# A change to a kernel

A Trainium2 kernel in raw Bass. Each change is traced through the code before it is run; then its result is given, and at the end why.

## The inputs

The reference program's inputs, by name, type and shape:

~~~text
x: float32 [16, 128, 256]
ctx_1024: float32 [16, 128, 256]
mask_BxS2_ff1: float32 [16, 128]
L0_xattn_Wq: float32 [256, 256]
L0_xattn_bq: float32 [256]
L0_xattn_Wk: float32 [256, 256]
L0_xattn_bk: float32 [256]
L0_xattn_Wv: float32 [256, 256]
L0_xattn_bv: float32 [256]
L0_xattn_Wo: float32 [256, 256]
L0_xattn_bo: float32 [256]
L0_ffn_Wr: float32 [256, 8]
L0_ffn_rb: float32 [8]
L0_ffn_W1: float32 [8, 256, 512]
L0_ffn_W2: float32 [8, 512, 256]
L0_ffn_W3: float32 [8, 256, 512]
L0_ffn_Ws1: float32 [256, 512]
L0_ffn_Ws2: float32 [512, 256]
L0_ffn_Ws3: float32 [256, 512]
L1_xattn_Wq: float32 [256, 256]
L1_xattn_bq: float32 [256]
L1_xattn_Wk: float32 [256, 256]
L1_xattn_bk: float32 [256]
L1_xattn_Wv: float32 [256, 256]
L1_xattn_bv: float32 [256]
L1_xattn_Wo: float32 [256, 256]
L1_xattn_bo: float32 [256]
L1_ffn_router_weight: float32 [16, 256]
L1_ffn_e_bias: float32 [16]
L1_ffn_gate_w: float32 [16, 128, 256]
L1_ffn_up_w: float32 [16, 128, 256]
L1_ffn_down_w: float32 [16, 256, 128]
L1_ffn_sh_gate_w: float32 [256, 256]
L1_ffn_sh_up_w: float32 [256, 256]
L1_ffn_sh_down_w: float32 [256, 256]
~~~

## The kernel

This version passes the check below. Parts that the changes do not touch are left out, as marked.

~~~python
from contextlib import ExitStack
import numpy as np
import concourse.bass as bass
from concourse import mybir
B, S, D = 16, 128, 256
HEADS, HD = 16, 16
P = 128
KT = D // P
BLK = 4
NBLK = B // BLK
TOK = B * S
N = BLK * S
GRP = 4
NG = HEADS // GRP
VW = 50
RING, RINGT = 6, 3
E0, E1 = 8, 16
TOP0, TOP1 = 2, 4
UNITS = 18
EPS = 1e-5
LOGIT_SCALE = 1.0 / 16.0
ROUTE_SCALE = 2.5
TILE = 256
TILES = (TOK * TOP0 + E0 * (TILE - 1)) // TILE
XW = D + 2
SHARED = UNITS - 2
BIG = 3.3895313892515355e38
def program(nc, x, ctxT, maskrow, tab_in, ident_in, aw, ab, arow, rw, rrow, fw, sort_in, empty_in, sorted_x, summed, out):
    F32, F32R = mybir.dt.float32, mybir.dt.float32r
    F16, BF16, I32 = mybir.dt.float16, mybir.dt.bfloat16, mybir.dt.int32
    ALU, ACT = mybir.AluOpType, mybir.ActivationFunctionType
    AX = mybir.AxisListType
    ds = bass.ds
    ctx = ExitStack()
    with ctx:
        def sb(stack, name, shape, dt):
            return stack.enter_context(nc.sbuf_tensor(name, shape, dt))
        def sem(name):
            return ctx.enter_context(nc.semaphore(name))
# ... lines 40 to 55 left out
        half_col = bias_col[0][:, 8:10]
        bv_row = [sb(ctx, f"bv_row{l}", [P, D], F32) for l in range(2)]
        bo_row = [sb(ctx, f"bo_row{l}", [P, D], F32) for l in range(2)]
        NE, TOPS = [E0, E1], [TOP0, TOP1]
# ... lines 60 to 62 left out
        EW = E1 + 8
        logit = sb(ctx, "logit", [P, B, E1], F32)
        score = sb(ctx, "score", [P, B, EW], F32)
# ... lines 66 to 70 left out
        tile_to = sb(ctx, "tile_to", [P, TILES, 2], I32)
        at = ExitStack()
        ctx_raw = sb(at, "ctx_raw", [P, KT, N], F32)
        ctx_hi = sb(at, "ctx_hi", [P, KT, N], F32R)
        ctx_lo = sb(at, "ctx_lo", [P, KT, N], F32R)
        aw_hi = sb(at, "aw_hi", [P, 6, KT, D], F32R)
        aw_lo = sb(at, "aw_lo", [P, 6, KT, D], F32R)
        rope_b = sb(at, "rope_b", [P, 2, N], F32)
        qk = sb(at, "qk", [P, 2, N], F32)
        k_parts = sb(at, "k_parts", [P, 2, KT, 2, N], F32R)
        gap = sb(at, "gap", [P, 6 * 1024], F32)
        v32 = sb(at, "v32", [P, 2, 2, D], F32)
        v_parts = sb(at, "v_parts", [P, BLK, HEADS, VW], BF16)
        q_parts = sb(at, "q_parts", [P, 2, KT, N], F32R)
        probT_hi = sb(at, "probT_hi", [P, RINGT, N], F16)
        probT_lo = sb(at, "probT_lo", [P, RINGT, N], F16)
        nmax = sb(at, "nmax", [P, 2, HEADS], F32)
        rden = sb(at, "rden", [P, 2, HEADS // 2], F32)
        o_raw = sb(at, "o_raw", [P, 2, HEADS // 2, VW], F32)
        o_sb = sb(at, "o_sb", [P, BLK, HEADS, HD], F32)
        oT_hi = sb(at, "oT_hi", [P, KT, N], F32R)
        oT_lo = sb(at, "oT_lo", [P, KT, N], F32R)
        st = ExitStack()
# ... lines 94 to 112 left out
        xn_all = sb(ft, "xn_all", [P, B, XW], F32)
# ... lines 114 to 134 left out
        bank = [ctx.enter_context(nc.psum_tensor(f"bank{i}", [P, 512], F32)) for i in range(8)]
# ... lines 136 to 139 left out
        s_store = sem("s_store")
        s_set = sem("s_set")
        s_vset = sem("s_vset")
        s_rope = sem("s_rope")
        s_wsplit = [sem(f"s_route_split{l}") for l in range(2)]
        def stage_sems(names, l):
            return {n: sem(f"{n}_{l}") for n in names}
        LN = {n: sem(n) for n in ("ln_stat", "ln_var", "ln_std", "ln_rstd", "ln_xn", "ln_T", "ln_hi", "ln_lo")}
        AT = [stage_sems(["aw_in0", "aw_in1", "aw_hi", "aw_lo", "ctx_in", "ctx_hi", "ctx_lo",
                          "proj", "qk", "qkhi", "qklo", "vps", "v32", "vhi", "vones", "vres", "vmid", "vlo",
                          "score", "max", "sub", "exp", "pT", "phi", "plo", "pv", "ocopy", "oadd", "rden", "olast",
                          "o", "oT", "ohi", "olo", "wo", "xadd", "xbo"], l)
              for l in range(2)]
        FF = [stage_sems(["w_in0", "w_in1", "w_hi", "w_lo", "up", "act", "hid", "hhi", "hlo", "y", "acc",
                          "route"], l) for l in range(2)]
        RT = {n: sem(n) for n in ("rprod", "rT", "rturn", "rcopy", "rfun_in", "rfun")}
        TS = stage_sems(["const_in", "const", "pick", "rank", "idx", "scatter", "tlabel", "w_in0", "w_in1", "w_hi", "w_lo",
                         "x_in0", "x_in1", "xT", "xhi", "xlo", "up", "act", "hid", "hhi", "hlo", "down", "ycopy",
                         "y_out0", "y_out1", "add"], "tile")
        def ln_bank(m, n, k):
            return (4 if m == 2 else 0) + 2 * (n % 2) + k
        NSORT = P + E0 + E0 * E0 + TILES + 1
        PAIRS = TILES // 2
        NW = [6, 4]
        JT = [2, 1]
        V_W, O_W = [4, 2], [5, 3]
        W_ORDER = [[2, 3, 0, 1, 4, 5], [1, 2, 0, 3]]
        KV_WEIGHTS = 2
        UNIT_W = [[(2, 3), (2, 3), (0, 1), (0, 1)], [(1,), (1,), (0,), (0,)]]
        GROUPS = BLK * NG
        HALF = UNITS // 2
        STEPS = 2 * NBLK
        def step_no(it, ls):
            return it * STEPS + ls
        def tile_no(it, ls, j, J):
            return it * (STEPS * J) + (ls * J + j)
# ... lines 176 to 189 left out
            def later_constants():
                sp.wait_ge(LN["ln_lo"], 2 * NBLK)
                sp.dma_start(mask_f, maskrow.to_broadcast([P, TOK])).then_inc(s_in, 16)
                sp.dma_start(bo_row[0][:], arow[0][1:2, :].to_broadcast([P, D])).then_inc(s_in, 16)
                sp.dma_start(bias_col[1][:], ab[1]).then_inc(s_in, 16)
                sp.dma_start(bv_row[1][:], arow[1][0:1, :].to_broadcast([P, D])).then_inc(s_in, 16)
                sp.dma_start(bo_row[1][:], arow[1][1:2, :].to_broadcast([P, D])).then_inc(s_in, 16)
                for l in range(2):
                    sp.dma_start(route_w[l][:], rw[l]).then_inc(s_in, 16)
                    sp.dma_start(route_b[l][:], rrow[l].to_broadcast([P, NE[l]])).then_inc(s_in, 16)
# ... lines 200 to 237 left out
                    def tile_x(it, q):
                        j = it * 2 + q
                        if isinstance(it, int) and it == 0:
                            pass
                        else:
                            sp.wait_ge(TS["xT"], j - 1)
                        rows = sorted_x[ds(j * TILE, TILE), :] if not isinstance(it, int) else \
                            sorted_x[j * TILE:(j + 1) * TILE, :]
                        sp.dma_start(xs[:, q], rows.rearrange("(c p) d -> p c d", p=P)).then_inc(TS[f"x_in{q}"], 16)
# ... lines 247 to 264 left out
        def _(pool):
            def add_bias(m, bo, a):
                for n in range(NBLK):
                    pool.wait_ge(LN["ln_xn"], 4 * (NBLK * m + n) + 4)
                    rows = xres[:, BLK * n:BLK * (n + 1), :]
                    nc.gpsimd.tensor_tensor(rows, rows, bo[:].unsqueeze(1).to_broadcast([P, BLK, D]),
                                            ALU.add).then_inc(a["xbo"], 1)
            def split_unit(f, it, par, W):
                pool.wait_ge(f[f"w_in{par}"], it * 16 + 16)
                raw = w_raw[:, par, 0:W]
                nc.gpsimd.tensor_tensor(w_hi[par][:, 0:W], raw, zero_col[:].to_broadcast([P, W]),
                                        ALU.subtract).then_inc(f["w_hi"], 1)
                pool.wait_ge(f["w_hi"], it * 2 + par + 1)
                nc.gpsimd.tensor_tensor(w_lo[par][:, 0:W], w_raw[:, par, 0:W],
                                        w_hi[par][:, 0:W].bitcast(F32), ALU.subtract).then_inc(f["w_lo"], 1)
            def context_low(a, m):
                pool.wait_ge(a["ctx_hi"], m + 1)
                nc.gpsimd.tensor_tensor(ctx_lo[:], ctx_raw[:], ctx_hi[:].bitcast(F32),
                                        ALU.subtract).then_inc(a["ctx_lo"], 1)
            def sorting():
# ... lines 285 to 288 left out
                def tile_weights(j, h):
                    if j == 1:
                        pool.wait_ge(FF[0]["w_lo"], 2)
                    elif j > 1:
                        pool.wait_ge(TS["w_lo"], 2 * j + h - 3)
                    if j:
                        pool.wait_ge(TS["w_hi"], 2 * j + h - 1)
                    nc.gpsimd.indirect_dma_start(
                        out=w_raw4[2 * (j % 2) + h], out_offset=None, in_=fw[0].rearrange("u p c -> (u p) c"),
                        in_offset=bass.IndirectOffsetOnAxis(ap=w_idx[:, h, j:j + 1], axis=0),
                        bounds_check=2 * E0 * P - 1, oob_is_err=True).then_inc(TS[f"w_in{h}"], 16)
# ... lines 300 to 303 left out
                for r in range(2):
                    if r:
                        pool.wait_ge(TS["scatter"], 16 * B)
                    nc.gpsimd.tensor_copy(xn_all[:, :, D + 1], place_w[:, r, :]).then_inc(TS["tlabel"], 1)
                    pool.wait_ge(TS["tlabel"], r + 2)
                    for b in range(B):
# ... lines 310 to 313 left out
                def tile_labels(j):
                    number = xs[:, j % 2, :, D]
                    pool.wait_ge(TS[f"x_in{j % 2}"], 16 * (j // 2 + 1))
                    nc.gpsimd.tensor_copy(tile_w[:, j, :], xs[:, j % 2, :, D + 1]).then_inc(TS["tlabel"], 1)
                    nc.gpsimd.tensor_copy(tile_to[:, j, :], number).then_inc(TS["tlabel"], 1)
                def tile_sum(j):
                    pool.wait_ge(TS["ycopy"], j + 1)
                    pool.wait_ge(TS["tlabel"], 3 + 2 * j + 2)
                    if j:
                        pool.wait_ge(TS[f"y_out{(j - 1) % 2}"], 32 * ((j - 1) // 2 + 1))
                    for c in range(2):
                        nc.gpsimd.indirect_dma_start(
                            out=summed, out_offset=bass.IndirectOffsetOnAxis(ap=tile_to[:, j, c:c + 1], axis=0),
                            in_=y_sb[:, j % 2, c, :], in_offset=None, bounds_check=TOK + TILE, oob_is_err=True,
                            compute_op=ALU.add).then_inc(TS[f"y_out{j % 2}"], 16)
                tile_labels(0)
                for j in range(1, TILES + 3):
# ... lines 331 to 334 left out
                    if j >= 3:
                        tile_sum(j - 3)
            nc.gpsimd.memset(first_row[:], 0.0).then_inc(s_set, 1)
            nc.gpsimd.memset(eps_col[:], EPS).then_inc(s_set, 1)
            nc.gpsimd.memset(zero_col[:], 0.0).then_inc(s_set, 1)
            pool.wait_ge(s_set, 3)
            for r in range(NG):
                nc.gpsimd.memset(first_row[32 * r:32 * r + 1, :], 1.0).then_inc(s_set, 1)
            pool.wait_ge(s_set, 7)
            def split_routers():
              for l in range(2):
                nc.gpsimd.tensor_copy(route_wr[l][:, :, 0, :], route_w[l][:]).then_inc(s_wsplit[l], 1)
                pool.wait_ge(s_wsplit[l], 1)
                nc.gpsimd.tensor_tensor(route_wr[l][:, :, 1, :], route_w[l][:],
                                        route_wr[l][:, :, 0, :].bitcast(F32), ALU.subtract).then_inc(s_wsplit[l], 1)
            for l in range(2):
                a, f = AT[l], FF[l]
                def value_parts(m):
                    for h in range(2):
                        parts = v_parts[:, 2 * h:2 * h + 2].rearrange("p b h w -> p (b h) w")
                        rest = v32[:, h].rearrange("p b (h d) -> p (b h) d", h=HEADS)
                        pool.wait_ge(a["vhi"], m * 2 + (h + 1))
                        nc.gpsimd.tensor_tensor(rest, rest, parts[:, :, 0:16], ALU.subtract).then_inc(a["vres"], 1)
                        pool.wait_ge(a["vres"], m * 2 + (h + 1))
                        nc.gpsimd.tensor_tensor(parts[:, :, 18:34], rest,
                                                zero_col[:].unsqueeze(2).to_broadcast([P, 2 * HEADS, HD]),
                                                ALU.subtract).then_inc(a["vmid"], 1)
                        pool.wait_ge(a["vmid"], m * 2 + (h + 1))
                        nc.gpsimd.tensor_tensor(parts[:, :, 34:50], rest, parts[:, :, 18:34],
                                                ALU.subtract).then_inc(a["vlo"], 1)
                def rotate(m, i):
                    pool.wait_ge(s_rope, m * 8 + 2 * (i + 1))
                    nc.gpsimd.tensor_tensor(qk[:, i % 2, :], qk[:, i % 2, :], rope_b[:, i % 2, :], ALU.add).then_inc(a["qk"], 1)
                def outputs(n, build):
                    for c in range(2 * BLK - 1):
                        if build and l == 0:
                            for i in {4: (0,), 5: (1, 2), 6: (3,)}.get(c, ()):
                                rotate(n + 1, i)
                        raw, dst = o_raw[:, c % 2], o_sb[:, c // 2, 8 * (c % 2):8 * (c % 2) + 8, :]
                        pool.wait_ge(a["ocopy"], n * 8 + (c + 1))
                        nc.gpsimd.tensor_tensor(dst, raw[:, :, 0:16], raw[:, :, 18:34], ALU.add).then_inc(a["oadd"], 1)
                        pool.wait_ge(a["oadd"], n * 14 + (2 * c + 1))
                        nc.gpsimd.tensor_tensor(dst, dst, raw[:, :, 34:50], ALU.add).then_inc(a["oadd"], 1)
                        pool.wait_ge(a["oadd"], n * 14 + (2 * c + 2))
                        pool.wait_ge(a["rden"], n * 8 + (c + 1))
                        nc.gpsimd.tensor_tensor(dst, dst, rden[:, c % 2].unsqueeze(2).to_broadcast([P, 8, HD]),
                                                ALU.mult).then_inc(a["o"], 1)
                nc.gpsimd.memset(v_parts[:, :, :, HD:HD + 2], 1.0).then_inc(a["vones"], 1)
                if l == 0:
                    context_low(a, 0)
# ... lines 385 to 407 left out
        def _(act):
            def ln_act(m, xn_of=lambda n, t: xn[:, n % 2, t, :]):
                def deviation(n):
                    act.wait_ge(LN["ln_var"], 4 * (NBLK * m + n) + 4)
                    nc.scalar.activation(std[:, n, :], meanvar[:, n, :, 1], ACT.Sqrt,
                                         bias=eps_col[:]).then_inc(LN["ln_std"], 1)
                def router_copy(n):
                    rows = slice(0, 2 * NE[m // 2])
                    act.wait_ge(RT["rprod"], NBLK * (m // 2) + n + 1)
                    if n >= 2:
                        act.wait_ge(RT["rturn"], NBLK * (m // 2) + n - 1)
                    nc.scalar.activation(act_sb[rows, n % 2, :], bank[4 + n % 2][rows, :], ACT.Copy).then_inc(RT["rT"], 1)
                deviation(0)
                for n in range(NBLK + 1):
                    if n < NBLK:
                        act.wait_ge(LN["ln_rstd"], 2 * (NBLK * m + n) + 2)
                        for t in range(BLK):
                            nc.scalar.activation(xn_of(n, t), xres[:, BLK * n + t, :], ACT.Identity,
                                                 bias=shift[:, n, t:t + 1],
                                                 scale=rstd[:, n, t:t + 1]).then_inc(LN["ln_xn"], 1)
                    for k in range(KT if n else 0):
                        act.wait_ge(LN["ln_T"], 2 * (NBLK * m + n) + k - 1)
# ... lines 430 to 437 left out
            def tile_weights_high(it, s):
                act.wait_ge(TS[f"w_in{s % 2}"], (it * 2 + (s // 2 + 1)) * 16)
                if s == 2 and isinstance(it, int) and it == 0:
                    act.wait_ge(FF[0]["y"], STEPS * 2)
                elif not (isinstance(it, int) and it == 0):
                    act.wait_ge(TS["down"], it * 4 + s - 3)
                nc.scalar.activation(w_hi4[s][:], w_raw4[s], ACT.Copy).then_inc(TS["w_hi"], 1)
            def tile_rows_high(it, q):
                act.wait_ge(TS["xT"], it * 2 + (q + 1))
                if not (isinstance(it, int) and it == 0):
                    act.wait_ge(TS["up"], it * 4 + (2 * q - 2))
                nc.scalar.activation(xsT_hi[:, q].rearrange("p k t -> p (k t)"), bank[4][:], ACT.Copy).then_inc(TS["xhi"], 1)
            def tile_out(it, q):
                act.wait_ge(TS["down"], it * 4 + (2 * q + 2))
                if not (isinstance(it, int) and it == 0):
                    act.wait_ge(TS[f"y_out{q}"], it * 32)
                j = it * 2 + q
                for c in range(2):
                    w = tile_w[:, j, c:c + 1] if isinstance(it, int) else tile_w[:, ds(j, 1), c]
                    last = nc.scalar.activation(y_sb[:, q, c, :], bank[5 + q][:, D * c:D * (c + 1)], ACT.Copy, scale=w)
                last.then_inc(TS["ycopy"], 1)
            def tile_step(it, s, ahead, more, first):
# ... lines 460 to 466 left out
                nc.scalar.activation(hid_hi[:, s % 2, 0, :], hid[:, s % 2, :],
                                     ACT.Copy).then_inc(TS["hhi"], 1)
                if ahead:
                    if first and s == 0:
                        tile_weights_high(0, 2)
                    tile_weights_high(it + (s + 3) // 4, (s + 3) % 4)
                if s % 2 == 0 and not (first and s == 0):
                    if s == 0:
                        tile_out(it - 1, 1)
                    else:
                        tile_out(it, 0)
            def experts(f, J, it, first, between=None):
                for ls in range(STEPS):
                    if between:
                        between(ls)
                    for j in range(J):
# ... lines 483 to 489 left out
                        nc.scalar.activation(hid_hi[:, ls % 2, j, :], hid[:, (ls * J + j) % 2, :],
                                             ACT.Copy).then_inc(f["hhi"], 1)
            act.wait_ge(s_set, 7)
            for l in range(2):
                a, f, J = AT[l], FF[l], JT[l]
                def weights_high(steps):
                    for i in steps:
                        act.wait_ge(a[f"aw_in{i % 2}"], 16 * (i // 2 + 1))
                        nc.scalar.activation(aw_hi[:, W_ORDER[l][i]].rearrange("p k d -> p (k d)"), aw_raw[:, i % 2, :],
                                             ACT.Copy).then_inc(a["aw_hi"], 1)
                def context_high(m):
                    act.wait_ge(a["ctx_in"], m * 16 + 16)
                    nc.scalar.activation(ctx_hi[:], ctx_raw[:], ACT.Copy).then_inc(a["ctx_hi"], 1)
                def unit_high(m, i):
                    if l == 1:
                        act.wait_ge(a["proj"], m * 4 + (i + 1))
                        if i >= 2:
                            act.wait_ge(a["qklo"], m * 6 + 2 * (i - 1))
                        nc.scalar.activation(qk[:, i % 2, :], bank[2 * (i % 2)][:], ACT.Identity,
                                             bias=bias_col[l][:, i:i + 1],
                                             scale=0.25 if i >= 2 else 1.0).then_inc(a["qk"], 1)
                    act.wait_ge(a["qk"], m * 4 + (i + 1))
                    if i >= 2:
                        nc.scalar.activation(q_parts[:, 0, i % 2, :], qk[:, i % 2, :], ACT.Copy).then_inc(a["qkhi"], 1)
                    else:
                        for h in range(2):
                            nc.scalar.activation(k_parts[:, 0, i, h, :], qk[:, i, :], ACT.Copy,
                                                 scale=half_col[:, h:h + 1]).then_inc(a["qkhi"], 1)
                def values_high(m):
                    for h in range(2):
                        act.wait_ge(a["v32"], m * 2 + (h + 1))
                        nc.scalar.activation(
                            v_parts[:, 2 * h:2 * h + 2].rearrange("p b h w -> p (b h) w")[:, :, 0:16],
                            v32[:, h].rearrange("p b (h d) -> p (b h) d", h=HEADS), ACT.Copy).then_inc(a["vhi"], 1)
                def exps(n, i):
                    b, g = divmod(i, NG)
                    dst = prob[:, i % RING, :]
                    if g % 2 == 0:
                        act.wait_ge(a["sub"], n * 8 + (i // 2 + 1))
                        nc.scalar.activation(dst, dst, ACT.Exp).then_inc(a["exp"], 1)
                    else:
                        act.wait_ge(a["max"], n * GROUPS + (i + 1))
                        for h in range(GRP):
                            last = nc.scalar.activation(dst[:, S * h:S * (h + 1)], bank[g][:, S * h:S * (h + 1)], ACT.Exp,
                                                        bias=nmax[:, b % 2, GRP * g + h:GRP * g + h + 1])
                        last.then_inc(a["exp"], 1)
                def output_copy(n, c):
                    act.wait_ge(a["pv"], n * GROUPS + (2 * c + 2))
                    if c >= 2:
                        act.wait_ge(a["o"], n * 8 + (c - 1))
                    nc.scalar.activation(o_raw[:, c % 2].rearrange("p h w -> p (h w)"),
                                         bank[6 + c % 2][:, 0:8 * VW], ACT.Copy).then_inc(a["ocopy"], 1)
                def attend(n, build):
                    for i in range(GROUPS):
# ... lines 544 to 548 left out
                        nc.scalar.activation(probT_hi[:, i % RINGT, :], bank[4 + i % 2][:],
                                             ACT.Copy).then_inc(a["phi"], 1)
                        if i + NG < GROUPS:
                            exps(n, i + NG)
# ... lines 553 to 560 left out
                    for k in range(KT):
                        act.wait_ge(a["oT"], n * 2 + (k + 1))
                        nc.scalar.activation(oT_hi[:, k, :], bank[4 + k][:], ACT.Copy).then_inc(a["ohi"], 1)
                    if build:
                        for g in range(NG):
# ... lines 566 to 591 left out
                E = NE[l]
# ... lines 593 to 595 left out
                def router_function():
                    act.wait_ge(RT["rfun_in"], l + 1)
                    nc.scalar.activation(rt[1][:, :, 0:E], rt[1][:, :, 0:E],
                                         ACT.Exp if l == 0 else ACT.Sigmoid).then_inc(RT["rfun"], 1)
                def between(ls):
                    if l == 0 and ls == 1:
                        router_function()
                    if ls >= STEPS - 2:
                        tile_weights_high(0, ls - (STEPS - 2))
# ... lines 605 to 625 left out
        def _(dve):
            def ln_dve(m, ready):
                def statistics(n):
                    ready(n)
                    for t in range(BLK):
                        nc.vector.bn_stats(stats[:, n % 2, t, :], xres[:, BLK * n + t, :]).then_inc(LN["ln_stat"], 1)
                    for t in range(BLK):
                        dve.wait_ge(LN["ln_stat"], 4 * (NBLK * m + n) + t + 1)
                        nc.vector.bn_aggr(meanvar[:, n, t, :], stats[:, n % 2, t, :]).then_inc(LN["ln_var"], 1)
                def low(n):
                    for k in range(KT):
                        dve.wait_ge(LN["ln_hi"], 2 * (NBLK * m + n) + k + 1)
                        cols = slice(N * n, N * (n + 1))
                        nc.vector.tensor_tensor(xT_lo[:, k, cols], bank[ln_bank(m, n, k)][:],
                                                xT_hi[:, k, cols].bitcast(F32), ALU.subtract).then_inc(LN["ln_lo"], 1)
                def scales(n):
                    dve.wait_ge(LN["ln_std"], (NBLK * m + n) + 1)
                    nc.vector.reciprocal(rstd[:, n, :], std[:, n, :]).then_inc(LN["ln_rstd"], 1)
                    dve.wait_ge(LN["ln_rstd"], 2 * (NBLK * m + n) + 1)
                    nc.vector.scalar_tensor_tensor(out=shift[:, n, :], in0=meanvar[:, n, :, 0], scalar=-1.0,
                                                   in1=rstd[:, n, :], op0=ALU.mult, op1=ALU.mult).then_inc(LN["ln_rstd"], 1)
# ... lines 647 to 655 left out
            def route(l, f):
                E, K = NE[l], TOPS[l]
                W = E + 8 - K
                done = [0]
                def link(ins):
                    done[0] += 1
                    ins.then_inc(f["route"], 1)
                    dve.wait_ge(f["route"], done[0])
                V = nc.vector
# ... lines 665 to 749 left out
            def sort_tokens(V, link, picked):
                E = E0
# ... lines 752 to 767 left out
            def tiles_experts(V, link):
                E, end = E0, ntile[:, 2]
                tile_c = sort_c[:, P + E + E * E:P + E + E * E + TILES]
                lane = sort_c[:, P + E + E * E + TILES:P + E + E * E + TILES + 1]
                link(V.tensor_tensor(cmp_t[:], end.unsqueeze(1).to_broadcast([P, TILES, E]),
                                     tile_c.unsqueeze(2).to_broadcast([P, TILES, E]), ALU.is_le))
                link(V.tensor_reduce(of_tile[:], cmp_t[:], AX.X, ALU.add))
                link(V.tensor_scalar(of_tile[:], of_tile[:], float(E - 1), float(2 * P), ALU.min, ALU.mult))
                link(V.tensor_scalar(w_row[:, 0], of_tile[:], lane, None, ALU.add))
                link(V.tensor_scalar(w_row[:, 1], w_row[:, 0], float(P), None, ALU.add))
            def tile_weights_low(it, s):
                dve.wait_ge(TS["w_hi"], it * 4 + (s + 1))
                nc.vector.tensor_tensor(w_lo4[s][:], w_raw4[s], w_hi4[s][:].bitcast(F32),
                                        ALU.subtract).then_inc(TS["w_lo"], 1)
            def tile_rows_low(it, q):
                dve.wait_ge(TS["xhi"], it * 2 + (q + 1))
                nc.vector.tensor_tensor(xsT_lo[:, q].rearrange("p k t -> p (k t)"), bank[4][:],
                                        xsT_hi[:, q].rearrange("p k t -> p (k t)").bitcast(F32),
                                        ALU.subtract).then_inc(TS["xlo"], 1)
            def tile_step(it, s, ahead, more):
                dve.wait_ge(TS["act"], it * 4 + (s + 1))
                nc.vector.tensor_tensor(hid[:, s % 2, :], bank[2 * (s % 2)][:], act_sb[:, s % 2, :],
                                        ALU.mult).then_inc(TS["hid"], 1)
                if s % 2 == 0 and more:
                    tile_rows_low(it + s // 2, 1 - s // 2)
                dve.wait_ge(TS["hhi"], it * 4 + (s + 1))
                nc.vector.tensor_tensor(hid_lo[:, s % 2, 0, :], hid[:, s % 2, :],
                                        hid_hi[:, s % 2, 0, :].bitcast(F32),
                                        ALU.subtract).then_inc(TS["hlo"], 1)
                if ahead:
                    tile_weights_low(it + s // 2, (s + 2) % 4)
            def tiles_back(n):
                dve.wait_ge(s_x[n], 32)
                rows = xres[:, BLK * n:BLK * (n + 1), :]
                nc.vector.tensor_tensor(rows, xn_all[:, BLK * n:BLK * (n + 1), 0:D], rows, ALU.add).then_inc(TS["add"], 1)
                dve.wait_ge(TS["add"], n + 1)
            def acc(f, it, ls, subs, first):
                par, n = divmod(ls, NBLK)
                for sub in subs:
                    dve.wait_ge(f["y"], step_no(it, ls) * 2 + (sub // 2 + 1))
                    if not (first and ls < NBLK):
                        dve.wait_ge(f["acc"], (step_no(it, ls) - NBLK) * 4 + (sub + 1))
                    rows = xres[:, BLK * n + sub, :]
                    nc.vector.scalar_tensor_tensor(
                        out=rows, in0=bank[4 + 2 * (ls % 2) + sub // 2][:, D * (sub % 2):D * (sub % 2 + 1)],
                        scalar=gate[:, ds(it * 2 + par, 1), BLK * n + sub] if not isinstance(it, int)
                        else gate[:, it * 2 + par, BLK * n + sub:BLK * n + sub + 1],
                        in1=rows, op0=ALU.mult, op1=ALU.add).then_inc(f["acc"], 1)
            def experts(f, J, it, first, between=None):
                for ls in range(STEPS):
                    if between:
                        between(ls)
                    for j in range(J):
                        t, r = tile_no(it, ls, j, J), (ls * J + j) % 2
                        dve.wait_ge(f["act"], t + 1)
                        nc.vector.tensor_tensor(hid[:, r, :], bank[2 * r][:], act_sb[:, r, :],
                                                ALU.mult).then_inc(f["hid"], 1)
                        subs = range(2 * j, 2 * j + 2) if J == 2 else range(BLK)
                        if ls >= 2:
# ... lines 827 to 830 left out
                        nc.vector.tensor_tensor(hid_lo[:, ls % 2, j, :], hid[:, r, :],
                                                hid_hi[:, ls % 2, j, :].bitcast(F32),
                                                ALU.subtract).then_inc(f["hlo"], 1)
            def first_constants():
                dve.wait_ge(s_in, 16 * 9)
                nc.vector.tensor_scalar(mask_b[:], mask_f, 1.0, -BIG, ALU.not_equal, ALU.mult).then_inc(s_vset, 1)
                nc.vector.tensor_scalar(bias_col[1][:, 2:4], bias_col[1][:, 2:4], 0.25, None, ALU.mult).then_inc(s_vset, 1)
            for l in range(2):
                a, f, J = AT[l], FF[l], JT[l]
                def weights_low(steps):
                    for i in steps:
                        w = W_ORDER[l][i]
                        dve.wait_ge(a["aw_hi"], i + 1)
                        nc.vector.tensor_tensor(aw_lo[:, w].rearrange("p k d -> p (k d)"), aw_raw[:, i % 2, :],
                                                aw_hi[:, w].rearrange("p k d -> p (k d)").bitcast(F32),
                                                ALU.subtract).then_inc(a["aw_lo"], 1)
                def unit_build(m, i):
                    r = i % 2
                    if l == 0:
                        dve.wait_ge(a["proj"], m * 4 + (i + 1))
                        if i >= 2:
                            dve.wait_ge(a["qklo"], m * 6 + 2 * (i - 1))
                        for c, dst in enumerate((qk, rope_b)):
                            nc.vector.scalar_tensor_tensor(
                                out=dst[:, r].rearrange("p (b s) -> p b s", b=BLK),
                                in0=bank[2 * r + c][:].rearrange("p (b s) -> p b s", b=BLK),
                                scalar=bias_col[l][:, 4 * c + i:4 * c + i + 1],
                                in1=rope_tab[:, i // 2, c].unsqueeze(1).to_broadcast([P, BLK, S]),
                                op0=ALU.add, op1=ALU.mult).then_inc(s_rope, 1)
                def unit_low(m, i):
                    r = i % 2
                    if i >= 2:
                        dve.wait_ge(a["qkhi"], m * 6 + (i + 3))
                        nc.vector.tensor_tensor(q_parts[:, 1, r, :], qk[:, r, :], q_parts[:, 0, r, :].bitcast(F32),
                                                ALU.subtract).then_inc(a["qklo"], 1)
                        return
                    for h in range(2):
                        dve.wait_ge(a["qkhi"], m * 6 + (2 * i + h + 1))
                        nc.vector.scalar_tensor_tensor(
                            out=k_parts[:, 1, r, h, :], in0=qk[:, r, :], scalar=half_col[:, h:h + 1],
                            in1=k_parts[:, 0, r, h, :].bitcast(F32), op0=ALU.mult,
                            op1=ALU.subtract).then_inc(a["qklo"], 1)
                def values(m):
                    for h in range(2):
                        dve.wait_ge(a["vps"], m * 2 + (h + 1))
                        nc.vector.tensor_tensor(v32[:, h], bank[h][:].rearrange("p (b d) -> p b d", b=2),
                                                bv_row[l][:].unsqueeze(1).to_broadcast([P, 2, D]),
                                                ALU.add).then_inc(a["v32"], 1)
                def shifted(n, i):
                    b, g = divmod(i, NG)
                    dve.wait_ge(a["score"], n * GROUPS + (i + 1))
                    grp = bank[g][:].rearrange("p (h t) -> p h t", h=GRP)
                    mx = nmax[:, b % 2, GRP * g:GRP * (g + 1)]
                    nc.vector.tensor_reduce(mx, grp, AX.X, ALU.max, negate=True).then_inc(a["max"], 1)
                    if g % 2 == 0:
                        dve.wait_ge(a["max"], n * GROUPS + (i + 1))
                        nc.vector.tensor_tensor(prob[:, i % RING, :].rearrange("p (h t) -> p h t", h=GRP), grp,
                                                mx.unsqueeze(2).to_broadcast([P, GRP, S]),
                                                ALU.add).then_inc(a["sub"], 1)
                def denominators(n, c):
                    dve.wait_ge(a["ocopy"], n * 8 + (c + 1))
                    nc.vector.reciprocal(rden[:, c % 2, :], o_raw[:, c % 2, :, HD]).then_inc(a["rden"], 1)
                def last_outputs(n):
                    raw, dst = o_raw[:, 1], o_sb[:, BLK - 1, 8:16, :]
                    nc.vector.tensor_tensor(dst, raw[:, :, 0:16], raw[:, :, 18:34], ALU.add).then_inc(a["olast"], 1)
                    dve.wait_ge(a["olast"], n * 2 + 1)
                    nc.vector.tensor_tensor(dst, dst, raw[:, :, 34:50], ALU.add).then_inc(a["olast"], 1)
                    dve.wait_ge(a["olast"], n * 2 + 2)
                    dve.wait_ge(a["rden"], n * 8 + 8)
                    nc.vector.tensor_tensor(dst, dst, rden[:, 1].unsqueeze(2).to_broadcast([P, 8, HD]),
                                            ALU.mult).then_inc(a["o"], 1)
                def attend(n, build):
                    for i in range(GROUPS):
# ... lines 904 to 908 left out
                        nc.vector.tensor_tensor(probT_lo[:, i % RINGT, :], bank[4 + i % 2][:],
                                                probT_hi[:, i % RINGT, :], ALU.subtract).then_inc(a["plo"], 1)
                        if i >= 5 and i % 2 == 1:
                            denominators(n, (i - 5) // 2)
# ... lines 913 to 919 left out
                    for k in range(KT):
                        dve.wait_ge(a["ohi"], n * 2 + (k + 1))
                        nc.vector.tensor_tensor(oT_lo[:, k, :], bank[4 + k][:], oT_hi[:, k, :].bitcast(F32),
                                                ALU.subtract).then_inc(a["olo"], 1)
                    if build:
                        for g in range(NG):
# ... lines 926 to 964 left out
                def between(ls):
                    if ls >= 1:
                        next(parts, None)
                    if l == 0 and ls >= STEPS - 2:
                        tile_weights_low(0, ls - (STEPS - 2))
# ... lines 970 to 993 left out
        def _(pe):
# ... lines 995 to 1007 left out
            def products(dst, left, right, finish=True):
                pairs = [(lh, rh) for k in range(KT)
                         for lh, rh in ((left[0](k), right[0](k)), (left[1](k), right[0](k)),
                                        (left[0](k), right[1](k)))]
                for i, (lh, rh) in enumerate(pairs):
                    last = nc.tensor.matmul(dst, lh, rh, start=(i == 0), stop=(i == len(pairs) - 1))
                return last
# ... lines 1015 to 1023 left out
                        def w(part):
                            return lambda k: part[par][:, (c * KT + k) * P * J + P * j:(c * KT + k) * P * J + P * (j + 1)]
# ... lines 1026 to 1047 left out
            def ranks():
                pe.wait_ge(TS["const"], 2)
                pe.wait_ge(TS["pick"], 2)
                dst = bank[7][:, 256:256 + (B + 1) * E0]
                nc.tensor.matmul(dst, before_bf[:], pick_bf[:].rearrange("p b e -> p (b e)"), start=True, stop=False)
                for b in range(B):
                    last = nc.tensor.matmul(dst.rearrange("p (b e) -> p b e", e=E0)[:, b + 1:B + 1, :], ones_bf[:],
                                            pick_bf[:, b, :].unsqueeze(1).to_broadcast([P, B - b, E0]),
                                            start=False, stop=(b == B - 1))
                last.then_inc(TS["rank"], 1)
            def tile_turn(it, q):
                pe.wait_ge(TS[f"x_in{q}"], it * 16 + 16)
                pe.wait_ge(TS["tlabel"], it * 4 + (3 + 2 * q + 2))
                if not (isinstance(it, int) and it == 0 and q == 0):
                    pe.wait_ge(TS["xlo"], it * 2 + q)
                for k in range(KT):
                    for c in range(2):
                        last = nc.tensor.transpose(bank[4][:, TILE * k + P * c:TILE * k + P * (c + 1)],
                                                   xs[:, q, c, P * k:P * (k + 1)], ident[:])
                last.then_inc(TS["xT"], 1)
# ... lines 1068 to 1076 left out
                        def w(part):
                            return lambda k: part[s][:, (c * KT + k) * 2 * P + P * j:(c * KT + k) * 2 * P + P * (j + 1)]
# ... lines 1079 to 1096 left out
            def tile_step(it, s, turn, ahead, first):
                if s % 2 == 0 and turn:
                    tile_turn(it + s // 2, 1 - s // 2)
                if ahead:
                    tile_up(it + (s + 1) // 4, (s + 1) % 4, first and s < 3)
                tile_down(it, s, first)
            def experts(l, f, J, it, first, final):
                for ls in range(STEPS):
                    if ls + 1 < STEPS:
                        up(l, f, J, it, ls + 1, first)
                    elif not final:
                        up(l, f, J, it + 1, 0, False)
                    down(f, J, it, ls, first)
            for l in range(2):
                a, f, J = AT[l], FF[l], JT[l]
                def block_cols(n):
                    return slice(n * N, n * N + N) if isinstance(n, int) else ds(n * N, N)
                def unit(m, i, first):
                    if i == 0:
                        pe.wait_ge(a["ctx_lo"], m + 1)
                    if i >= 2:
                        pe.wait_ge(a["qk"], m * 4 + (i - 1))
                    elif not first:
                        pe.wait_ge(a["exp"], (m - 1) * GROUPS + (14 + 2 * i))
                    for c, w in enumerate(UNIT_W[l][i]):
                        def wt(part):
                            return lambda k: part[:, w, k, P * (i % 2):P * (i % 2 + 1)]
                        if i < 2:
# ... lines 1125 to 1127 left out
                        last = products(bank[2 * (i % 2) + c][:], (wt(aw_hi), wt(aw_lo)), right)
                    last.then_inc(a["proj"], 1)
                def values(m):
                    pe.wait_ge(a["qk"], m * 4 + 3)
                    for b in range(BLK):
                        rows = slice(P * b, P * (b + 1))
                        last = products(bank[b // 2][:, D * (b % 2):D * (b % 2 + 1)],
                                        (lambda k: ctx_hi[:, k, rows], lambda k: ctx_lo[:, k, rows]),
                                        (lambda k: aw_hi[:, V_W[l], k, :], lambda k: aw_lo[:, V_W[l], k, :]))
                        if b % 2:
                            last.then_inc(a["vps"], 1)
                def scores(n, i):
                    b, g = divmod(i, NG)
                    if i == 0:
                        pe.wait_ge(a["qklo"], n * 6 + 6)
                        pe.wait_ge(a["v32"], n * 2 + 2)
                    if b >= 1:
                        pe.wait_ge(a["sub"], n * 8 + (i - NG) // 2 + 1)
                        pe.wait_ge(a["exp"], n * GROUPS + (i + 1 - NG + 1))
                    cols = slice(S * b, S * (b + 1))
                    for u in range(KT):
                        for part, (pq, pk) in enumerate(((0, 0), (1, 0), (0, 1))):
                            for r in (g, g + 1):
                                rows = slice(32 * r, 32 * r + 32)
                                last = nc.tensor.matmul(bank[r][:, 256 * u:256 * u + 256], q_parts[rows, pq, u, cols],
                                                        k_parts[rows, pk, u, :, cols], start=(part == 0),
                                                        stop=(part == 2 and l == 0))
                                if u == KT - 1 and part == 2 and l == 0:
                                    last.then_inc(a["score"], 1)
                        if l == 1:
                            at_tok = slice((n * BLK + b) * S, (n * BLK + b + 1) * S)
                            for r in (g, g + 1):
                                rows = slice(32 * r, 32 * r + 32)
                                row = mask_b[rows, at_tok].unsqueeze(1).to_broadcast([32, 2, S])
                                last = nc.tensor.matmul(
                                    bank[r][:, 256 * u:256 * u + 256].rearrange("p (h t) -> p h t", h=2),
                                    first_row[rows, :], row, start=False, stop=True)
                                if u == KT - 1:
                                    last.then_inc(a["score"], 1)
                def turned(n, i):
                    pe.wait_ge(a["exp"], n * GROUPS + (i + 1))
                    if i >= 2:
                        pe.wait_ge(a["plo"], n * GROUPS + (i - 1))
                    for h in range(GRP):
                        last = nc.tensor.transpose(bank[4 + i % 2][:, S * h:S * (h + 1)],
                                                   prob[:, i % RING, S * h:S * (h + 1)], ident[:])
                    last.then_inc(a["pT"], 1)
                def weighed(n, i):
                    b, g = divmod(i, NG)
                    pe.wait_ge(a["plo"], n * GROUPS + (i + 1))
                    if i == 0:
                        pe.wait_ge(a["vlo"], n * 2 + 2)
                    if b >= 1 and g % 2 == 0:
                        pe.wait_ge(a["ocopy"], n * 8 + (2 * b - 2 + g // 2 + 1))
# ... lines 1182 to 1247 left out
                E = NE[l]
                def router_products(n):
                    pe.wait_ge(LN["ln_lo"], 2 * (NBLK * (2 * l + 1) + n + 1))
                    if n == 0:
                        pe.wait_ge(s_wsplit[l], 2)
                    if n >= 2:
                        pe.wait_ge(RT["rT"], NBLK * l + n - 1)
                    pairs = [(p[:, k, N * n:N * (n + 1)], k) for k in range(KT) for p in (xT_hi, xT_lo)]
                    for i, (p, k) in enumerate(pairs):
                        last = nc.tensor.matmul(bank[4 + n % 2][0:2 * E, :], route_wr[l][:, k].rearrange("p c e -> p (c e)"),
                                                p, start=(i == 0), stop=(i == len(pairs) - 1))
                    last.then_inc(RT["rprod"], 1)
                def router_turn(n):
                    pe.wait_ge(RT["rT"], NBLK * l + n + 1)
                    for t in range(BLK):
                        at_col = 2 * E * (BLK * n + t)
                        last = nc.tensor.transpose(bank[7][:, at_col:at_col + 2 * E],
                                                   act_sb[0:2 * E, n % 2, P * t:P * (t + 1)], ident[0:2 * E, 0:2 * E])
                    last.then_inc(RT["rturn"], 1)
                def router(n):
                    router_products(n)
                    if n >= 1:
                        router_turn(n - 1)
                    if n == NBLK - 1:
                        router_turn(n)
# ... lines 1273 to 1299 left out
def kernel(**inputs):
# ... lines 1301 to 1304 left out
    def tiles(w):
        return w.reshape(w.shape[0] // P, P, w.shape[1]).transpose(1, 0, 2)
    def flat(w):
        t = tiles(w)
        return t.reshape(P, -1)
# ... lines 1310 to 1330 left out
        cols = [b["k"][order], b["q"][order], b["k"][partner[order]], b["q"][partner[order]]]
# ... lines 1332 to 1334 left out
    rows = [np.arange(E0) * TILE, (np.arange(E0)[None, :] < np.arange(E0)[:, None]).reshape(-1), np.arange(TILES)]
    arrays["sort"] = np.concatenate([ahead, np.tile(np.concatenate(rows).astype(np.float32), (P, 1)),
# ... lines 1337 to 1344 left out
    def unit(linear, gated, out):
        return np.concatenate([flat(linear), flat(gated), flat(out)], axis=1)
# ... lines 1347 to 1358 left out
    ap = {k[3:]: nc.dram_tensor(k, v.shape, _mybir.dt.from_np(v.dtype), kind="ExternalInput").ap()
          for k, v in arrays.items()}
    out = nc.dram_tensor("out_x", (B, S, D), _mybir.dt.float32, kind="ExternalOutput").ap()
    sorted_x = nc.dram_tensor("sorted_x", (TILES * TILE, XW), _mybir.dt.float32, kind="Internal").ap()
    summed = nc.dram_tensor("summed", (1 + TOK + TILE, D), _mybir.dt.float32, kind="Internal").ap()
# ... lines 1364 to 1369 left out
~~~

## The check

Each version is built for the chip and then run in the instruction-level simulator with its race detector on. The run must end, and the outputs must be finite and agree with the reference within bounds. A version can fail by a data race, a semaphore race, a deadlock, NaN or inf, wrong values, a read of memory that it has not written, or a refusal by the build. The simulator fills memory that was never written with NaN and refuses most reads of bytes that still belong to an earlier tile.

## Change 1, to the kernel above

~~~diff
--- before.py
+++ after.py
@@ -77,11 +77,12 @@
         aw_lo = sb(at, "aw_lo", [P, 6, KT, D], F32R)
         rope_b = sb(at, "rope_b", [P, 2, N], F32)
         qk = sb(at, "qk", [P, 2, N], F32)
-        k_parts = sb(at, "k_parts", [P, 2, KT, 2, N], F32R)
-        gap = sb(at, "gap", [P, 6 * 1024], F32)
+        k_half = sb(at, "k_half", [P, KT, 2, N], F32)
+        q_full = sb(at, "q_full", [P, KT, N], F32)
+        gap = sb(at, "gap", [P, 7 * 1024], F32)
         v32 = sb(at, "v32", [P, 2, 2, D], F32)
         v_parts = sb(at, "v_parts", [P, BLK, HEADS, VW], BF16)
-        q_parts = sb(at, "q_parts", [P, 2, KT, N], F32R)
+        gap2 = sb(at, "gap2", [P, 2 * 1024], F32)
         probT_hi = sb(at, "probT_hi", [P, RINGT, N], F16)
         probT_lo = sb(at, "probT_lo", [P, RINGT, N], F16)
         nmax = sb(at, "nmax", [P, 2, HEADS], F32)
@@ -146,7 +147,7 @@
             return {n: sem(f"{n}_{l}") for n in names}
         LN = {n: sem(n) for n in ("ln_stat", "ln_var", "ln_std", "ln_rstd", "ln_xn", "ln_T", "ln_hi", "ln_lo")}
         AT = [stage_sems(["aw_in0", "aw_in1", "aw_hi", "aw_lo", "ctx_in", "ctx_hi", "ctx_lo",
-                          "proj", "qk", "qkhi", "qklo", "vps", "v32", "vhi", "vones", "vres", "vmid", "vlo",
+                          "proj", "qk", "kfirst", "ksecond", "vps", "v32", "vhi", "vones", "vres", "vmid", "vlo",
                           "score", "max", "sub", "exp", "pT", "phi", "plo", "pv", "ocopy", "oadd", "rden", "olast",
                           "o", "oT", "ohi", "olo", "wo", "xadd", "xbo"], l)
               for l in range(2)]
@@ -364,7 +365,8 @@
                                                 ALU.subtract).then_inc(a["vlo"], 1)
                 def rotate(m, i):
                     pool.wait_ge(s_rope, m * 8 + 2 * (i + 1))
-                    nc.gpsimd.tensor_tensor(qk[:, i % 2, :], qk[:, i % 2, :], rope_b[:, i % 2, :], ALU.add).then_inc(a["qk"], 1)
+                    dst = qk[:, i % 2, :] if i < 2 else q_full[:, i % 2, :]
+                    nc.gpsimd.tensor_tensor(dst, qk[:, i % 2, :], rope_b[:, i % 2, :], ALU.add).then_inc(a["qk"], 1)
                 def outputs(n, build):
                     for c in range(2 * BLK - 1):
                         if build and l == 0:
@@ -503,18 +505,16 @@
                 def unit_high(m, i):
                     if l == 1:
                         act.wait_ge(a["proj"], m * 4 + (i + 1))
-                        if i >= 2:
-                            act.wait_ge(a["qklo"], m * 6 + 2 * (i - 1))
-                        nc.scalar.activation(qk[:, i % 2, :], bank[2 * (i % 2)][:], ACT.Identity,
+                        dst = qk[:, i, :] if i < 2 else q_full[:, i % 2, :]
+                        if i < 2 and not (isinstance(m, int) and m == 0):
+                            act.wait_ge(a["ksecond"], m * 2 + i)
+                        nc.scalar.activation(dst, bank[2 * (i % 2)][:], ACT.Identity,
                                              bias=bias_col[l][:, i:i + 1],
                                              scale=0.25 if i >= 2 else 1.0).then_inc(a["qk"], 1)
-                    act.wait_ge(a["qk"], m * 4 + (i + 1))
-                    if i >= 2:
-                        nc.scalar.activation(q_parts[:, 0, i % 2, :], qk[:, i % 2, :], ACT.Copy).then_inc(a["qkhi"], 1)
-                    else:
-                        for h in range(2):
-                            nc.scalar.activation(k_parts[:, 0, i, h, :], qk[:, i, :], ACT.Copy,
-                                                 scale=half_col[:, h:h + 1]).then_inc(a["qkhi"], 1)
+                    if i < 2:
+                        act.wait_ge(a["qk"], m * 4 + (i + 1))
+                        nc.scalar.activation(k_half[:, i, 0, :], qk[:, i, :], ACT.Copy,
+                                             scale=half_col[:, 0:1]).then_inc(a["kfirst"], 1)
                 def values_high(m):
                     for h in range(2):
                         act.wait_ge(a["v32"], m * 2 + (h + 1))
@@ -849,7 +849,10 @@
                     if l == 0:
                         dve.wait_ge(a["proj"], m * 4 + (i + 1))
                         if i >= 2:
-                            dve.wait_ge(a["qklo"], m * 6 + 2 * (i - 1))
+                            dve.wait_ge(a["kfirst"], m * 2 + (i - 1))
+                            dve.wait_ge(a["ksecond"], m * 2 + (i - 1))
+                        elif not (isinstance(m, int) and m == 0):
+                            dve.wait_ge(a["qk"], m * 4)
                         for c, dst in enumerate((qk, rope_b)):
                             nc.vector.scalar_tensor_tensor(
                                 out=dst[:, r].rearrange("p (b s) -> p b s", b=BLK),
@@ -858,18 +861,10 @@
                                 in1=rope_tab[:, i // 2, c].unsqueeze(1).to_broadcast([P, BLK, S]),
                                 op0=ALU.add, op1=ALU.mult).then_inc(s_rope, 1)
                 def unit_low(m, i):
-                    r = i % 2
-                    if i >= 2:
-                        dve.wait_ge(a["qkhi"], m * 6 + (i + 3))
-                        nc.vector.tensor_tensor(q_parts[:, 1, r, :], qk[:, r, :], q_parts[:, 0, r, :].bitcast(F32),
-                                                ALU.subtract).then_inc(a["qklo"], 1)
-                        return
-                    for h in range(2):
-                        dve.wait_ge(a["qkhi"], m * 6 + (2 * i + h + 1))
-                        nc.vector.scalar_tensor_tensor(
-                            out=k_parts[:, 1, r, h, :], in0=qk[:, r, :], scalar=half_col[:, h:h + 1],
-                            in1=k_parts[:, 0, r, h, :].bitcast(F32), op0=ALU.mult,
-                            op1=ALU.subtract).then_inc(a["qklo"], 1)
+                    if i < 2:
+                        dve.wait_ge(a["qk"], m * 4 + (i + 1))
+                        nc.vector.tensor_scalar(k_half[:, i, 1, :], qk[:, i, :], half_col[:, 1:2], None,
+                                                ALU.mult).then_inc(a["ksecond"], 1)
                 def values(m):
                     for h in range(2):
                         dve.wait_ge(a["vps"], m * 2 + (h + 1))
@@ -1139,21 +1134,21 @@
                 def scores(n, i):
                     b, g = divmod(i, NG)
                     if i == 0:
-                        pe.wait_ge(a["qklo"], n * 6 + 6)
+                        pe.wait_ge(a["qk"], n * 4 + 4)
+                        pe.wait_ge(a["kfirst"], n * 2 + 2)
+                        pe.wait_ge(a["ksecond"], n * 2 + 2)
                         pe.wait_ge(a["v32"], n * 2 + 2)
                     if b >= 1:
                         pe.wait_ge(a["sub"], n * 8 + (i - NG) // 2 + 1)
                         pe.wait_ge(a["exp"], n * GROUPS + (i + 1 - NG + 1))
                     cols = slice(S * b, S * (b + 1))
                     for u in range(KT):
-                        for part, (pq, pk) in enumerate(((0, 0), (1, 0), (0, 1))):
-                            for r in (g, g + 1):
-                                rows = slice(32 * r, 32 * r + 32)
-                                last = nc.tensor.matmul(bank[r][:, 256 * u:256 * u + 256], q_parts[rows, pq, u, cols],
-                                                        k_parts[rows, pk, u, :, cols], start=(part == 0),
-                                                        stop=(part == 2 and l == 0))
-                                if u == KT - 1 and part == 2 and l == 0:
-                                    last.then_inc(a["score"], 1)
+                        for r in (g, g + 1):
+                            rows = slice(32 * r, 32 * r + 32)
+                            last = nc.tensor.matmul(bank[r][:, 256 * u:256 * u + 256], q_full[rows, u, cols],
+                                                    k_half[rows, u, :, cols], start=True, stop=(l == 0))
+                            if u == KT - 1 and l == 0:
+                                last.then_inc(a["score"], 1)
                         if l == 1:
                             at_tok = slice((n * BLK + b) * S, (n * BLK + b + 1) * S)
                             for r in (g, g + 1):
~~~

### Trace

1. Hunks in order.
 - Allocations: `k_parts` and `q_parts` go; `k_half` [P,2,2,512], `q_full` [P,2,512] and `gap2` come; `gap` grows from 6 to 7 times 1024 words.
 - Semaphores: `qkhi`, `qklo` become `kfirst`, `ksecond`.
 - Pool `rotate`: units 2 and 3 write `q_full[:, i % 2]`.
 - ACT `unit_high`: l=1 destination and waits; the split becomes one `k_half[:, i, 0]` write.
 - DVE `unit_build`: new waits. DVE `unit_low`: only `k_half[:, i, 1]`.
 - PE `scores`: new waits, one F32 matmul per (u, r) in place of three F32R ones.

2. Space. Removed: `k_parts` 2·2·2·512·4 = 16384 bytes, `gap` 24576, `q_parts` 8192, together 49152. Added: 8192 + 4096 + 28672 + 8192 = 49152. The offset of `v32` past `qk` was 16384+24576 = 40960 and is 8192+4096+28672 = 40960; `gap2` has the size of `q_parts`. Nothing after moves, and `k_half` plus `q_full` (12288 bytes) lie inside the old `k_parts`. Overlaid tensors therefore meet no newly occupied byte.

3. Is the score product the same? Operands are `q_full[rows, u, cols]`, [32,128], and `k_half[rows, u, :, cols]`, [32,2,128], giving 256 columns of `bank[r]`. The three old parts were hi·hi, lo·hi and hi·lo; a full F32 product replaces them. `k_half[:, i, 0]` is `qk * half_col[:, 0:1]`, `k_half[:, i, 1]` is `qk * half_col[:, 1:2]`, the two factors the old split used. Every u, h, row and column is written. Both operands are F32 in SBUF with matching partitions, and 256 F32 columns stay within one bank.

4. Do accumulation flags hold? For l=0 each (u, r) is one matmul with `start=True, stop=True`. For l=1 it is `stop=False`, then the mask matmul with `start=False` on the same columns before u moves on. The Trainium skill's page on PSUM says that a first matmul clears written bits over the whole bank, not the data; at u=1 the u=0 group is already complete, so its sums stay. In l=0, `score` rises once for r=g and once for r=g+1 at u=1: two per call, the old count, so `shifted` at i+1 still matches.

5. First block, l=0 (m=0). `unit_build(0,0)` has no new wait and writes `qk[:,0]`, `rope_b[:,0]`; s_rope reaches 2; `rotate(0,0)` waits 2, rewrites `qk[:,0]`, `qk`=1. ACT waits 1 and writes `k_half[:,0,0]`, kfirst=1; DVE waits 1 and writes `k_half[:,0,1]`, ksecond=1. `unit_build(0,2)` overwrites `qk[:,0]` after waiting kfirst ≥ 1 and ksecond ≥ 1, so both readers are finished; `rope_b[:,0]` was read by the rotate before `qk`=1, which kfirst implies. Unit 3 waits 2 and 2 alike. `rotate(0,2)` writes `q_full[:,0]`, `rotate(0,3)` writes `q_full[:,1]`, and `qk`=4.

6. Does `scores(0,0)` wait for everything? It waits `qk` ≥ 4, kfirst ≥ 2, ksecond ≥ 2 and `v32` ≥ 2. Those cover q halves, both k writers and the values' banks 0 and 1. Banks 2 and 3 were last read by `unit_build` of unit 3, which precedes `rotate` of unit 3 through s_rope, hence precedes `qk`=4. In l=1 the ACT read of bank 2 itself increments `qk`. Both cases are covered.

7. Middle block, l=0, m=2. `unit_build(2,0)` waits `qk` ≥ 8: `rotate(1,2)` and `rotate(1,3)` have finished reading `qk` and `rope_b`. Since `scores(1,0)` itself needed `qk` ≥ 8, this wait asks for nothing late. Only Pool increments `qk` in l=0 and only ACT in l=1, with separate semaphores per l; kfirst is ACT's alone and ksecond DVE's alone, so no threshold has two possible meanings.

8. Can `rotate(m,2)` overwrite `q_full` while scores of m-1 still read it? `rotate(2,2)` needs s_rope ≥ 22, hence proj ≥ 11, hence PE `unit(2,2)`, issued after `unit(2,1)`, which waited `exp` ≥ 1·16+16 = 32. All sixteen groups of block 1 have then been exponentiated, so all score matmuls are done. The l=1 writer waits the same proj and is covered by the same chain.

9. Can `k_half` be overwritten early? `unit(m,0)` waits for exp only to (m-1)·16+14, and `scores(m-1,14)` still reads `k_half`. The old `k_parts` writes by ACT followed the same `qk` wait, but DVE's used to follow ACT's. Now DVE's write follows `qk` directly. It depends on proj(m,0), and the TensorE page of the Trainium skill says matmuls start and complete in program order; if `scores(m-1,14)` is issued before `unit(m,0)`, both writers are ordered. The PE order is in the left-out part of `attend`. `scores(·,14)` waits for exp only to 12 of its block, an earlier point than the unit's 14, so nothing printed shows it issued later.

10. l=1, `qk` reuse. ACT at m=1, i=0 waits ksecond ≥ 2, both reads of block 0. At i=1 it waits ksecond ≥ 3, which is `unit_low(1,0)` of the same block, one more than the overwrite of `qk[:,1]` needs. Could that be a cycle? `unit_low(1,0)` waits `qk` ≥ 5, given by `unit_high(1,0)`, earlier on ACT. A cycle would need DVE to place, before `unit_low(1,0)`, something that waits for ACT work behind `unit_high(1,1)`. Those positions are in the left-out part of `attend`. The old code already made `unit_high(m,2)` wait for `unit_low(m,0)`, so the new wait only comes one unit sooner. In printed dependencies there is no cycle; the placement stays the open point. At the last block, m=3, i=1, the wait is 7, met by `unit_low(3,0)` likewise.

11. At l=1, m=0, no wait precedes the `qk` write. Its old readers are l=0's last rotates and k copies, which l=0's scores waited for, and the write follows proj of l=1, issued by PE after those scores. Unit 2 of l=1 no longer waits for low work, because it writes `q_full`, whose readers step 8 covered.

12. Operands of the new DVE line: `tensor_scalar` reads `qk` and a [P,1] F32 scalar at partition 0, and writes F32 SBUF; the Vector page of the Trainium skill allows such a scalar. `half_col` was already the scalar of the old `unit_low`. Within the printed lines no `qkhi`, `qklo`, `k_parts` or `q_parts` remains.

13. Weighing. Arithmetic, space, counts and the write-after-read chains close. The riskiest new access is DVE's `k_half[:, i, 1, :]` write, read by PE and closed by `pe.wait_ge(a["ksecond"], n * 2 + 2)`. The remaining doubt is the wait ksecond ≥ m·2+i at i=1, whose surroundings are left out; a hang would be the failure there. The forecast is a pass.

Verdict before the run: it passes the check (chance of passing: 78 in 100).

### Result

The version passed the check.

## Why change 1 passed

A near version failed with a data race:

~~~text
RaceCondition: Single-core race (core 0)
WRITE(xn_all) without proper synchronization with prior op WRITE(v_parts) which is Pool instruction #329, but this WRITE is only synchronized with Pool instructions through #320. The current op is SDMA packets on HWDGE queue of SP (qSPDynamicHW) engines 0,1,2,3,4,5,6,7,8,9,10,11,12,13,14,15 (#60 on engine 0).
Prior Instruction I-1043 :  PL Memset out=[dt.bfloat16@v_parts_set+16:[[3200, 128], [50, 64], [1, 2]]] mode=Const constant=16256  update:S[vones_1]++1
[cut]
~~~

From that version to this one:

~~~diff
--- before.py
+++ after.py
@@ -80,7 +80,8 @@
         k_half = sb(at, "k_half", [P, KT, 2, N], F32)
         q_full = sb(at, "q_full", [P, KT, N], F32)
-        gap = sb(at, "gap", [P, 9 * 1024], F32)
+        gap = sb(at, "gap", [P, 7 * 1024], F32)
         v32 = sb(at, "v32", [P, 2, 2, D], F32)
         v_parts = sb(at, "v_parts", [P, BLK, HEADS, VW], BF16)
+        gap2 = sb(at, "gap2", [P, 2 * 1024], F32)
         probT_hi = sb(at, "probT_hi", [P, RINGT, N], F16)
         probT_lo = sb(at, "probT_lo", [P, RINGT, N], F16)
~~~

It holds because `v32` and `v_parts` stay at their old offsets. Past the end of `qk`, the old code put 16384 + 24576 = 40960 bytes before `v32`; the new one puts 8192 + 4096 + 28672 = 40960. `gap2` (8192) fills the place of `q_parts`, so what follows stays too.

The near version had `gap` at `9 * 1024` and no `gap2`. Its total is also 49152, but `v32` moved 8192 bytes up. `v_parts` (6400 bytes) then ran from 53248 to 59648, inside what had been `q_parts` (51456 to 59648). The message shows the new place shared with `xn_all`: the SP DMA that writes `xn_all` was ordered with Pool only through #320, while `nc.gpsimd.memset(v_parts[:, :, :, HD:HD + 2], 1.0)` for l=1 is Pool #329. No printed wait stands directly before that memset. The DMA is likely the one whose rows `tiles_back` adds; its issue is left out.

The lines that keep it right are `gap` at `7 * 1024` and `gap2` after `v_parts`. The rule, that a DMA's write and Pool's write to shared bytes need proper synchronization, comes from the message; the offsets come from the code. Harm of the near version on a chip: not run.

The trace in hindsight. The forecast was right. Step 2 decided it: its sums (49152 against 49152, `v32` at 40960 both times) recount correctly, and the offset of `v32`, not the equal total, is what separates this version from the near one. It did not name `xn_all` as the tensor at risk.

Step 11 is false in "no wait precedes the qk write": `act.wait_ge(a["proj"], m * 4 + (i + 1))` precedes it, with values 1 and 2 at m=0; only the `ksecond` wait is skipped.

The counts in steps 5 to 8 and 10 recount right. Steps 9 and 10 rested on the left-out `attend`, and step 11 on unseen PE order; the pass settles in the simulator the doubt in step 10 about ksecond ≥ m·2+i and the order assumed in step 9.

To carry over. When a change shrinks a buffer in a hand-laid SBUF stack overlaid by a later phase, add up the offset of each following tensor and not only the total. A tensor that slides onto another phase's bytes needs an ordering that its old place did not need.
